# A change to a kernel

A Trainium2 kernel in raw Bass. Each change is traced through the code before it is run; then its result is given, and at the end why.

## The inputs

The reference program's inputs, by name, type and shape:

~~~text
L0_attn_hidden_states: float32 [2, 2048, 256]
L0_attn_Wq: float32 [256, 256]
L0_attn_bq: float32 [256]
L0_attn_Wk: float32 [256, 256]
L0_attn_bk: float32 [256]
L0_attn_Wv: float32 [256, 256]
L0_attn_bv: float32 [256]
L0_ffn_W_r: float32 [256, 256]
L0_ffn_W_k: float32 [256, 256]
L0_ffn_W_v: float32 [256, 256]
L0_ffn_mu_r: float32 [256]
L0_ffn_mu_k: float32 [256]
~~~

## The kernel

This version passes the check below. Parts that the changes do not touch are left out, as marked.

~~~python
import itertools
from contextlib import ExitStack
import numpy as np
import concourse.bass as bass
from concourse import mybir
F32 = mybir.dt.float32
BF16 = mybir.dt.bfloat16
ALU = mybir.AluOpType
ACT = mybir.ActivationFunctionType
AX = mybir.AxisListType
BATCH, SEQ, DIM = 2, 2048, 256
HEADS, HEAD_DIM = 16, 16
PAIRS = HEAD_DIM // 2
P = 128
CHUNKS = DIM // P
TOK = 512
HALF = SEQ // 2
BLOCKS = SEQ // TOK
TILES = SEQ // P
TPB = TOK // P
ALL_HEADS = BATCH * HEADS
LAST = ALL_HEADS - 1
A_GROUPS = BATCH * BLOCKS
PARTS = 3
BAND_GROUPS = [(a, PARTS - a) for a in range(PARTS)]
LOADS = 2 * PARTS
ROWS = sum(reps for _, reps in BAND_GROUPS) * HEAD_DIM
ROWS_M = ROWS + PARTS
VCOLS = 32
SCALE = float(HEAD_DIM) ** -0.5
EPS = 1e-5
DMA = 16
QUAD = 4
QUADS = ALL_HEADS // QUAD
QUAD_ROWS = QUAD * HEAD_DIM
QUAD_STEPS = 6
STACKS = 4
STAGES = 8
UNITS = TILES * BLOCKS
SCORE_BANKS = 3
PV_CREDIT = 2
RING_CREDIT = 2
MAX_UNITS = 2 * TILES
LEAD = 3
EARLY = 2 * LEAD
NEG_CYCLE = TILES - LEAD + 1
CTX_BUFS = 2
R_AHEAD = 2
FLIPS = 4 * 4
POOL_BLOCKS = 2
RECIP_CYCLE = 4
STAT_HEAD, STAT_CYCLE, AGGR_CYCLE = HEADS + 1, 7, 9
FLIP_HEAD, FLIP_CYCLES = HEADS + 8, (6, 10)
MIXED_BUFS = 3
GATE_BUFS = 3
POOL_OUT = BLOCKS
END = A_GROUPS - 1
LATE_TURNS = range(BLOCKS + 1, A_GROUPS)
POOL_LATE = range(BLOCKS + 2, A_GROUPS)
LATE = TPB - 2
def projections():
    for b in range(BATCH):
        first = b * QUADS // BATCH
        yield from (("qk", first, n) for n in range(BLOCKS))
        if b == 0:
            yield from (("v", b, n) for n in range(TILES // 2))
        yield from (("qk", g, n) for g in range(first + 1, first + QUADS // BATCH) for n in range(BLOCKS))
        if b > 0:
            yield from (("v", b, n) for n in range(TILES // 2))
WORK = list(projections())
EARLY_V = BLOCKS + TILES // 2
BEFORE_MAXIMA = EARLY_V + 1
FIRST_ORDER = [0, BLOCKS, 1, BLOCKS + 1, 2, 3]
PLACE = {n: place for place, n in enumerate([*FIRST_ORDER, *range(len(FIRST_ORDER), len(WORK))])}
STORED = {(g, n): s for s, (g, n) in enumerate((g, n) for kind, g, n in WORK if kind == "qk" and g > 0)}
def period_ops(h):
    for kt in range(TILES):
        ops = []
        for u in (2 * kt + EARLY, 2 * kt + EARLY + 1):
            if u < MAX_UNITS:
                if h + 1 <= LAST:
                    ops.append(("max", h + 1, u))
                    if u == MAX_UNITS - 1:
                        ops.append(("cut", h + 1, 0))
            elif h + 2 <= LAST:
                ops.append(("max", h + 2, u - MAX_UNITS))
        if 0 < h < LAST and kt == 0:
            ops.insert(1, ("turn", h - 1, 0))
        if 0 < h < LAST and kt == RECIP_CYCLE:
            ops.append(("recip", h - 1, 0))
        if kt == STAT_CYCLE and 0 <= h - STAT_HEAD < POOL_BLOCKS * TPB:
            ops.insert(1, ("stat", h - STAT_HEAD, 0))
        if kt == AGGR_CYCLE and 0 <= h - STAT_HEAD < POOL_BLOCKS * TPB:
            ops.insert(1, ("aggr", h - STAT_HEAD, 0))
        flip = (h - FLIP_HEAD) * len(FLIP_CYCLES)
        if kt in FLIP_CYCLES and 0 <= flip < POOL_BLOCKS * TPB:
            ops.insert(1, ("flip", flip + FLIP_CYCLES.index(kt), 0))
        yield ops
OPENING = [("max", 0, u) for u in range(MAX_UNITS)] + [("cut", 0, 0)]
OPENING += [("max", 1, 0), ("max", 1, 1), ("neg", 0, 0)] + [("max", 1, u) for u in range(2, EARLY)]
HELD_BACK = (("max", 0, MAX_UNITS - 1), ("max", 1, 1), ("max", 1, 2), ("max", 1, 3), ("max", 1, 4))
def ring_len(ops):
    return sum(kind in ("max", "neg") for kind, _, _ in ops)
RING_BASE = [ring_len(OPENING)]
FIRST_NEG_READ = ring_len(OPENING[:OPENING.index(("neg", 0, 0)) + 1])
for _h in range(ALL_HEADS):
    RING_BASE.append(RING_BASE[_h] + sum(ring_len(_ops) for _ops in period_ops(_h)))
RING_TOTAL = RING_BASE[ALL_HEADS]
def neg_place(h):
    return NEG_CYCLE, BLOCKS - 1 if h < LAST else 0
def item(h, kt, j):
    return h * UNITS + kt * BLOCKS + j + h + (h < LAST and (kt, j) >= neg_place(h + 1))
def neg_item(h):
    return item(h - 1, *neg_place(h)) - 1
def stacked(h):
    return DMA * LOADS * (h // STACKS + 1 + (h % STACKS == 0))
def build(nc, x_tok, x_ch, w_first, w_qk, b_qk, w_v, b_v, w_rkv, mu, cos_t, sin_t, ident, ident_h, out):
    raw_d = nc.dram_tensor("qk_raw", (QUADS, P, SEQ), F32, kind="Internal").ap()
    turned_d = nc.dram_tensor("y_turned_late", (A_GROUPS, CHUNKS * P, TOK), F32, kind="Internal").ap()
    with ExitStack() as ctx:
        def sb(name, shape, dt=F32):
            return ctx.enter_context(nc.sbuf_tensor(name, shape, dt))
        def pb(name, shape):
            return ctx.enter_context(nc.psum_tensor(name, shape, F32))
        def sem(name):
            return ctx.enter_context(nc.semaphore(name))
        v_all = sb("v_all", [P, ALL_HEADS, TILES, HEAD_DIM])
        xz = sb("xz", [P, BATCH * TILES * DIM])
        q_stack = sb("q_stack", [P, STACKS, SEQ], BF16)
        k_stack = sb("k_stack", [P, STACKS, SEQ], BF16)
# ... lines 131 to 135 left out
        id16 = sb("id16", [P, P], BF16)
        w_qk_s = sb("w_qk_s", [P, CHUNKS, QUADS // BATCH * P])
        w_v_s = sb("w_v_s", [P, CHUNKS, DIM])
        b_qk_s = sb("b_qk_s", [P, QUADS // BATCH + 1])
        b_v_s = sb("b_v_s", [P, DIM])
        w_rkv_s = sb("w_rkv_s", [P, 3, CHUNKS, DIM])
# ... lines 142 to 148 left out
        neg_rows = sb("neg_rows", [P, P], BF16)
        zeros = sb("zeros", [P, TILES])
        eps_s = sb("eps_s", [P, TILES])
        minus_half = sb("minus_half", [P, TILES])
        recip = sb("recip", [P, CTX_BUFS, TILES])
        stats = sb("stats", [P, BATCH * TILES, 6])
        moments = sb("moments", [P, BATCH * TILES, 2])
        rstd = sb("rstd", [P, BATCH * TILES])
        rstd2 = sb("rstd2", [P, BATCH * TILES])
        shift = sb("shift", [P, (A_GROUPS - POOL_OUT) * TPB])
        x_s = xz[:, :].rearrange("p (b c t) -> p b c t", b=BATCH, c=CHUNKS)
        z_all = xz[:, :].rearrange("p (t b d) -> p t b d", b=BATCH, d=DIM)
        stage = probs[:, :, :, :].rearrange("p g j t -> p (g j) t")
        cuts = rope[:, 0:3 * SEQ].bitcast(BF16).rearrange("p (b a t) -> p b a t", b=2, a=PARTS)
# ... lines 163 to 167 left out
        def cut(words):
            a = rope[:, taken[0]:taken[0] + words]
            taken[0] += words
            return a
# ... lines 172 to 190 left out
        proj_ps = (*score_ps, pv_ps)
        ring_halves = [ring[:, c * TOK:(c + 1) * TOK] for ring in ring_ps for c in range(2)]
        banks = [proj_ps[n % len(proj_ps)][:, :] for n in range(len(WORK))]
        banks[BLOCKS:2 * BLOCKS] = ring_halves
        turn_ps = ring_ps[0]
        r_ps = [ring_ps[n != 1] for n in range(A_GROUPS)]
        final = item(LAST, TILES - 1, BLOCKS - 1)
        key_ps = [tuple(score_ps[(final - back) % SCORE_BANKS][:, :] for back in (2, 1)) for _ in range(A_GROUPS)]
        key_ps[END - 1] = tuple(ring_halves[0:2])
        last_value_ps = (score_ps[final % SCORE_BANKS], ring_halves[0], ring_halves[1], pv_ps)
        value_ps = (score_ps[final % SCORE_BANKS], pv_ps)
        x_in = [sem(f"x_in{i}") for i in range(A_GROUPS)]
        w_first_in = sem("w_first_in")
        b_first_in = sem("b_first_in")
        x_first_in = sem("x_first_in")
        w_qk_in = sem("w_qk_in")
        w_v_in = sem("w_v_in")
        b_v_in = sem("b_v_in")
        tables_in = [sem(f"tables_in{i}") for i in range(BLOCKS)]
        ident_in = sem("ident_in")
        projected = sem("projected")
        evacuated = sem("evacuated")
        stage_out = [sem(f"stage_out{i}") for i in range(STAGES)]
        quad0_taken = sem("quad0_taken")
        swap_ready = sem("swap_ready")
        raw_in = sem("raw_in")
        products = sem("products")
        rot_ready = sem("rot_ready")
        high_ready = sem("high_ready")
        rest_ready = sem("rest_ready")
        mid_ready = sem("mid_ready")
        low_ready = sem("low_ready")
        quad_step = sem("quad_step")
        quad_ready = sem("quad_ready")
        stack_in = [sem(f"stack_in{i}") for i in range(STACKS)]
        ones_set = sem("ones_set")
        neg_in = [sem(f"neg_in{i}") for i in range(STACKS)]
        scores_ready = sem("scores_ready")
        exps_done = sem("exps_done")
        pv_done = sem("pv_done")
        pv_turned = sem("pv_turned")
        v_aug_ready = sem("v_aug_ready")
        ring_filled = sem("ring_filled")
        ring_freed = sem("ring_freed")
        neg_ready = sem("neg_ready")
        neg_step = sem("neg_step")
        neg_cut = sem("neg_cut")
        recip_ready = sem("recip_ready")
        ctx_ready = sem("ctx_ready")
        x_tok_in = sem("x_tok_in")
        z_ready = sem("z_ready")
        c_in = sem("c_in")
        c_small = sem("c_small")
        stat_step = sem("stat_step")
        moments_ready = sem("moments_ready")
        eps_added = sem("eps_added")
        last_eps = sem("last_eps")
        rstd_ready = sem("rstd_ready")
        rstd2_ready = sem("rstd2_ready")
        y_pool_ready = sem("y_pool_ready")
        flip_ready = sem("flip_ready")
        y_landed = [sem(f"y_landed{n}") for n in range(BLOCKS)]
        y_late_ready = sem("y_late_ready")
        y_pool_late = sem("y_pool_late")
        late_flipped = sem("late_flipped")
        late_out = [sem(f"late_out{n}") for n in LATE_TURNS]
        late_in = [sem(f"late_in{n}") for n in LATE_TURNS]
        y_ready = sem("y_ready")
        y_turned = sem("y_turned")
        y_ch_ready = sem("y_ch_ready")
        edge_ready = sem("edge_ready")
        prev_ready = sem("prev_ready")
        mixed_ready = sem("mixed_ready")
        r_ready = sem("r_ready")
        k_ready = sem("k_ready")
        gate_ready = sem("gate_ready")
        relu_ready = sem("relu_ready")
        key_ready = sem("key_ready")
        kv_ready = sem("kv_ready")
        gated_ready = sem("gated_ready")
        z2_ready = sem("z2_ready")
        out_ready = sem("out_ready")
        last_ready = sem("last_ready")
        last_added = sem("last_added")
        shift_ready = sem("shift_ready")
        act_out = sem("act_out")
        out_done = sem("out_done")
        block = ctx.enter_context(nc.Block())
        def after(eng, signal, count):
            if count > 0:
                eng.wait_ge(signal, count)
        def half_of(i):
            return slice(i * HALF, (i + 1) * HALF)
        def block_of(n):
            return slice(n * TOK, (n + 1) * TOK)
        def z_tile(tile):
            return z_all[:, tile % TILES, tile // TILES, :]
        def z_block(n):
            t = n % BLOCKS * TPB
            return z_all[:, t:t + TPB, n // BLOCKS, :]
        @block.sync
        def _(sp):
            def load_x(n):
                b, t = n // BLOCKS, n % BLOCKS * TOK
                sp.dma_start(x_s[:, b, :, t:t + TOK], x_ch[:, :, n * TOK:(n + 1) * TOK].rearrange("c p t -> p c t"))\
                    .then_inc(x_in[n], DMA)
            def load_part(h, part, t):
                buf, side, row = h % STACKS, h // QUAD % 2, h % QUAD * HEAD_DIM
                q = cuts[row:row + HEAD_DIM, side, :, t]
                k = cuts[QUAD_ROWS + row:QUAD_ROWS + row + HEAD_DIM, side, :, t]
                first = 0
                for a, reps in BAND_GROUPS:
                    rows = slice(first * HEAD_DIM, (first + reps) * HEAD_DIM)
                    first += reps
                    if a == part:
                        sp.dma_start(q_stack[rows, buf, t], q[:, a:a + 1, :].broadcast_to([HEAD_DIM, reps, t.stop - t.start]))\
# ... lines 307 to 311 left out
            def load_stacks(h):
                for part in range(PARTS):
                    yield from load_part(h, part, slice(0, SEQ))
            def store_raw(n):
                _, g, t = WORK[n]
                s = STORED[g, t]
                sp.wait_ge(evacuated, n - BLOCKS + 1)
                sp.dma_start(raw_d[g, :, t * TOK:(t + 1) * TOK], stage[:, s % STAGES, :])\
                    .then_inc(stage_out[s % STAGES], DMA)
            def load_raw(g):
                for n in range(BLOCKS):
                    s = STORED[g, n]
                    sp.wait_ge(stage_out[s % STAGES], (s // STAGES + 1) * DMA)
                if g == 1:
                    sp.wait_ge(low_ready, BLOCKS)
                else:
                    sp.wait_ge(quad_ready, g - 1)
                sp.dma_start(raw, raw_d[g, :, :]).then_inc(raw_in, DMA)
                for e in range(2):
                    sp.dma_start(swapped[e::2, :], raw_d[g, 1 - e::2, :]).then_inc(raw_in, DMA)
            def load_neg(h):
                if h == 0:
                    sp.wait_ge(ring_freed, RING_CREDIT + FIRST_NEG_READ)
                else:
                    sp.wait_ge(exps_done, SCORE_BANKS + neg_item(h) + 1)
                sp.dma_start(q_stack[ROWS:ROWS_M, h % STACKS, :], neg_rows[0:PARTS * TILES, :])\
                    .then_inc(neg_in[h % STACKS], DMA)
            for c, signal in enumerate((x_first_in, x_in[0])):
                sp.dma_start(x_s[:, 0, c, 0:TOK], x_ch[c, :, 0:TOK]).then_inc(signal, DMA)
            def load_tables(n):
                t = block_of(n)
                sp.dma_start(cos_s[:, t], cos_t[:, t]).then_inc(tables_in[n], DMA)
                sp.dma_start(sin_s[:, t], sin_t[:, t]).then_inc(tables_in[n], DMA)
# ... lines 345 to 373 left out
            sp.wait_ge(evacuated, len(WORK) - BLOCKS)
            for b in range(BATCH):
                sp.dma_start(z_all[:, :, b, :], x_tok[b * SEQ:(b + 1) * SEQ, :].rearrange("(t p) d -> p t d", p=P))\
                    .then_inc(x_tok_in, DMA)
            sp.dma_start(w_rkv_s[:, :, :, :], w_rkv.rearrange("w (c p) n -> p w c n", p=P)).then_inc(c_in, DMA)
            sp.dma_start(mu_s[:, :, :], mu).then_inc(c_in, DMA)
            def land(n):
                sp.wait_ge(flip_ready, (n + 1) * TPB)
                after(sp, edge_ready, n if n > 1 else 0)
                src = flipped_y[:, n % 2, :].rearrange("p (m b t) -> p b m t", m=CHUNKS * TPB, t=VCOLS)
                dst = y_ch[:, n % 2].rearrange("p c (q a t) -> p a (c q) t", q=TPB, t=VCOLS)
                for a in range(P // VCOLS):
                    for b in range(P // VCOLS):
                        sp.dma_start(dst[b * VCOLS:(b + 1) * VCOLS, a], src[a * VCOLS:(a + 1) * VCOLS, b])\
                            .then_inc(y_landed[n], DMA)
# ... lines 389 to 413 left out
            for g in range(A_GROUPS - 1):
                if g < POOL_OUT:
                    sp.wait_ge(out_ready, g + 1)
                else:
                    sp.wait_ge(act_out, (g - POOL_OUT + 1) * TPB)
                sp.dma_start(out_t[:, g * TPB:(g + 1) * TPB, :], z_block(g))\
                    .then_inc(out_done, DMA)
            for q in range(LATE, TPB):
                sp.wait_ge(last_ready, q - LATE + 1)
                sp.dma_start(out_t[:, END * TPB + q, :], z_block(END)[:, q]).then_inc(out_done, DMA)
            sp.wait_ge(out_done, DMA * (END + 1 + TPB - LATE))
        @block.tensor
        def _(pe):
            pe.sem_inc(pv_done, PV_CREDIT)
            def project(n):
# ... lines 429 to 434 left out
                if kind == "qk":
                    b, t = a * BATCH // QUADS, i * TOK
                    m = a % (QUADS // BATCH) * P
                    if n == 0:
                        pe.wait_ge(w_first_in, DMA)
# ... lines 440 to 462 left out
            def maximum(k, h, unit):
                pe.wait_ge(ring_freed, k + 1)
                buf, qt, lo = h % STACKS, unit // 2, unit % 2 * 2 * TOK
                if unit == 0:
                    pe.wait_ge(stack_in[buf], stacked(h))
                for c in range(2):
                    for g in range(0, P, VCOLS):
                        mm = pe.matmul(ring_ps[k % 2][g:g + VCOLS, c * TOK:(c + 1) * TOK],
                                       q_stack[0:ROWS, buf, qt * P + g:qt * P + g + VCOLS],
                                       k_stack[0:ROWS, buf, lo + c * TOK:lo + (c + 1) * TOK], start=True, stop=True)
                    if c:
                        mm.then_inc(ring_filled, 1)
                    yield
            def negatives(h, bank):
                pe.wait_ge(neg_cut, h + 1)
                rows = neg_cuts[:, :, :].rearrange("p a t -> p (a t)")
                for g in range(0, PARTS * TILES, VCOLS):
                    top = min(g + VCOLS, PARTS * TILES)
                    mm = pe.matmul(bank[g:top, 0:P], rows[:, g:top], id16[:, :], start=True, stop=True)
                return mm
            def ring_ops(ops, k):
                for kind, h, unit in ops:
                    if kind == "max":
                        yield from maximum(k, h, unit)
                        k += 1
                    elif kind == "neg":
                        pe.wait_ge(ring_freed, k + 1)
                        negatives(h, ring_ps[k % 2]).then_inc(ring_filled, 1)
                        k += 1
                        yield
            def pv(h, kt):
                for j in range(BLOCKS):
                    pe.wait_ge(exps_done, SCORE_BANKS + item(h, kt, j) + 1)
                    mm = pe.matmul(pv_ps[j * VCOLS:(j + 1) * VCOLS, :], v_aug[:, h % 2, kt, :],
                                   probs[:, kt % 2, j, :], start=kt == 0, stop=kt == TILES - 1,
                                   skip_group_check=True)
                mm.then_inc(pv_done, 1)
            def turn(n):
                pe.wait_ge(y_ready, n - BLOCKS + 1)
                if n == BLOCKS:
                    pe.wait_ge(gate_ready, R_AHEAD)
                after(pe, y_ch_ready, n - BLOCKS)
                for c in range(CHUNKS):
                    for q in range(TPB):
                        mm = pe.transpose(turn_ps[:, c * TOK + q * P:c * TOK + (q + 1) * P],
                                          y_blk[n][:, q, c * P:(c + 1) * P], id32[:, :])
                mm.then_inc(y_turned, 1)
# ... lines 510 to 559 left out
            def pv_before(h, kt):
                if kt > 0:
                    if kt == 1:
                        if h == 0:
                            pe.wait_ge(evacuated, len(WORK) - BLOCKS)
                        pe.wait_ge(v_aug_ready, h + 1)
                        after(pe, pv_turned, h)
                    pv(h, kt - 1)
                elif h > 0:
                    pv(h - 1, TILES - 1)
# ... lines 570 to 616 left out
            def last_value():
                pe.wait_ge(key_ready, END + 1)
                for q in range(TPB):
                    if q % (TPB - 1) == 0:
                        pe.wait_ge(gated_ready, 2 * END - 1 + (q > 0))
                    for c in range(CHUNKS):
                        mm = pe.matmul(last_value_ps[q][:, 0:DIM], key_act[:, END % 2, c, q * P:(q + 1) * P],
                                       w_rkv_s[:, 2, c, :], start=c == 0, stop=c == CHUNKS - 1)
                    mm.then_inc(kv_ready, 1)
# ... lines 626 to 640 left out
        def _(act):
            act.dma_start(w_qk_s[:, :, 0:P], w_first).then_inc(w_first_in, DMA)
            act.wait_ge(b_first_in, DMA)
            def take(n):
# ... lines 645 to 650 left out
                else:
                    q = a % (QUADS // BATCH)
                    s = STORED[a, i]
                    after(act, stage_out[s % STAGES], s // STAGES * DMA)
# ... lines 655 to 657 left out
            def cut_high(n):
                t = block_of(n)
                act.wait_ge(rot_ready, n + 1)
                act.activation(cuts[:, 0, 0, t], raw[:, t], ACT.Copy).then_inc(high_ready, 1)
            def cut_mid(n):
                t = block_of(n)
                act.wait_ge(rest_ready, n + 1)
                act.activation(cuts[:, 0, 1, t], raw[:, t], ACT.Copy).then_inc(mid_ready, 1)
# ... lines 666 to 683 left out
            def period(h):
                for kt in range(TILES):
                    act.wait_ge(pv_done, h * TILES + kt + 1)
                    for j in range(BLOCKS):
                        if h < LAST and (kt, j) == neg_place(h + 1):
                            copy_neg(h + 1)
                        n = item(h, kt, j)
                        act.wait_ge(scores_ready, n + 1)
                        act.activation(probs[:, kt % 2, j, :], score_ps[n % SCORE_BANKS][:, :], ACT.Exp,
                                       scale=SCALE).then_inc(exps_done, 1)
            def copy_neg(h):
                n = neg_item(h)
                act.wait_ge(scores_ready, n + 1)
                act.wait_ge(neg_in[(h - 1) % STACKS], ((h - 1) // STACKS + 1) * DMA)
                act.copy(neg_rows[0:PARTS * TILES, :], score_ps[n % SCORE_BANKS][0:PARTS * TILES, 0:P])\
                    .then_inc(exps_done, 1)
# ... lines 700 to 716 left out
            def sigmoid(n):
                act.wait_ge(r_ready, n + 1)
                after(act, gated_ready, 2 * (n - GATE_BUFS + 1))
                act.activation(gate[:, n % GATE_BUFS].rearrange("p t d -> p (t d)"), r_ps[n][:, :], ACT.Sigmoid)\
                    .then_inc(gate_ready, 1)
            def last_sigmoid(half):
                t = slice(2 * half, 2 * half + 2)
                act.wait_ge(r_ready, END + half + 1)
                act.activation(gate[:, END % GATE_BUFS, t].rearrange("p t d -> p (t d)"),
                               r_ps[END][:, half * TOK:(half + 1) * TOK], ACT.Sigmoid).then_inc(gate_ready, 1)
# ... lines 727 to 739 left out
            def finish_tiles(n, count):
                act.wait_ge(shift_ready, n - POOL_OUT + 1)
                first, column = n * TPB, (n - POOL_OUT) * TPB
                for q in range(count):
                    act.activation(z_tile(first + q), z_tile(first + q), ACT.Identity,
                                   bias=shift[:, column + q:column + q + 1],
                                   scale=rstd2[:, first + q:first + q + 1]).then_inc(act_out, 1)
            act.wait_ge(c_small, 1)
            act.wait_ge(ones_set, 2)
# ... lines 749 to 751 left out
            for n in range(A_GROUPS - 1):
# ... lines 753 to 756 left out
                take_key(n + 1)
                if n > POOL_OUT:
                    finish_tiles(n - 1, TPB)
            for half in range(2):
                last_sigmoid(half)
            finish_tiles(END - 1, TPB)
            finish_tiles(END, LATE)
            act.wait_ge(act_out, (END - POOL_OUT) * TPB + LATE)
            act.dma_start(out.rearrange("(t p) d -> p t d", p=P)[:, END * TPB:END * TPB + LATE, :], z_block(END)[:, 0:LATE])\
                .then_inc(out_done, DMA)
        @block.gpsimd
        def _(pool):
            pool.memset(k_stack[ROWS:ROWS_M, :, :], 1.0).then_inc(ones_set, 1)
            pool.wait_ge(ones_set, 1)
            pool.memset(zeros[:, :], 0.0)
            pool.memset(eps_s[:, :], EPS)
            pool.memset(minus_half[:, :], -0.5)
            pool.memset(v_aug[:, :, :, HEAD_DIM + 1:VCOLS], 0.0)
            pool.memset(v_aug[:, :, :, HEAD_DIM:HEAD_DIM + 1], 1.0).then_inc(ones_set, 1)
            pool.wait_ge(ones_set, 2)
            def lay_v(h):
                if h > 1:
                    pool.wait_ge(pv_done, PV_CREDIT + (h - 1) * TILES)
                d = h % HEADS * HEAD_DIM
                pool.tensor_tensor(v_aug[:, h % 2, :, 0:HEAD_DIM], v_all[:, h],
                                   b_v_s[:, d:d + HEAD_DIM].unsqueeze(1).broadcast_to([P, TILES, HEAD_DIM]), ALU.add)\
                    .then_inc(v_aug_ready, 1)
            def cut_maxima(h):
                pool.wait_ge(neg_ready, h + 1)
                pool.tensor_tensor(neg_cuts[:, 0, :], neg_max[:, :], zeros[:, :], ALU.add).then_inc(neg_step, 1)
                pool.wait_ge(neg_step, h * 3 + 1)
                pool.tensor_tensor(neg_rest[:, :], neg_max[:, :], neg_cuts[:, 0, :], ALU.subtract).then_inc(neg_step, 1)
                pool.wait_ge(neg_step, h * 3 + 2)
                pool.tensor_tensor(neg_cuts[:, 1, :], neg_rest[:, :], zeros[:, :], ALU.add).then_inc(neg_step, 1)
                pool.wait_ge(neg_step, h * 3 + 3)
                pool.tensor_tensor(neg_cuts[:, 2, :], neg_rest[:, :], neg_cuts[:, 1, :], ALU.subtract)\
                    .then_inc(neg_cut, 1)
            def add_context(h):
                pool.wait_ge(recip_ready, h + 1)
                after(pool, z_ready, h)
                pool.tensor_tensor(ctx_part[:, :, :], ctx_turn[:, h % CTX_BUFS, :, 0:HEAD_DIM],
                                   recip[:, h % CTX_BUFS].unsqueeze(2).broadcast_to([P, TILES, HEAD_DIM]), ALU.mult)\
                    .then_inc(ctx_ready, 1)
                pool.wait_ge(ctx_ready, h + 1)
                z = z_heads[:, :, h, :]
                pool.tensor_tensor(z, z, ctx_part[:, :, :], ALU.add).then_inc(z_ready, 1)
            def turn_quad(g):
                pool.wait_ge(raw_in, 3 * g * DMA)
                pool.tensor_tensor(raw, raw, cos_s, ALU.mult).then_inc(quad_step, 1)
                pool.tensor_tensor(swapped, swapped, sin_s, ALU.mult).then_inc(quad_step, 1)
            def cut_quad_high(g):
                base = (g - 1) * QUAD_STEPS
                pool.wait_ge(quad_step, base + 2)
                pool.tensor_tensor(raw, raw, swapped, ALU.add).then_inc(quad_step, 1)
                if g > 1:
                    for b in range(STACKS):
                        pool.wait_ge(stack_in[b], stacked((g - 2) * QUAD + b))
                pool.wait_ge(quad_step, base + 3)
                pool.tensor_copy(cuts[:, g % 2, 0, :], raw).then_inc(quad_step, 1)
            def cut_quad_mid(g):
                base = (g - 1) * QUAD_STEPS
                pool.wait_ge(quad_step, base + 4)
                pool.tensor_tensor(raw, raw, cuts[:, g % 2, 0, :], ALU.subtract).then_inc(quad_step, 1)
                pool.wait_ge(quad_step, base + 5)
                pool.tensor_copy(cuts[:, g % 2, 1, :], raw).then_inc(quad_step, 1)
            def cut_quad_low(g):
                pool.wait_ge(quad_step, g * QUAD_STEPS)
                pool.tensor_tensor(cuts[:, g % 2, 2, :], raw, cuts[:, g % 2, 1, :], ALU.subtract).then_inc(quad_ready, 1)
            eps_count = [0]
            def inverse(dst, lo, hi, count, signal):
                pool.wait_ge(moments_ready, count)
                pool.tensor_tensor(dst[:, lo:hi], moments[:, lo:hi, 1], eps_s[:, 0:hi - lo], ALU.add).then_inc(eps_added, 1)
                eps_count[0] += 1
                pool.wait_ge(eps_added, eps_count[0])
                pool.tensor_tensor(dst[:, lo:hi], dst[:, lo:hi], minus_half[:, 0:hi - lo], ALU.pow).then_inc(signal, 1)
            def normalise(n, signal):
                pool.wait_ge(rstd_ready, n + 1)
                for q in range(TPB):
                    tile = n * TPB + q
                    ins = pool.tensor_scalar(y_blk[n][:, q, :], z_tile(tile), moments[:, tile, 0:1],
                                             rstd[:, tile:tile + 1], ALU.subtract, ALU.mult)
                ins.then_inc(signal, 1)
            pool.wait_ge(b_v_in, DMA)
            pool.wait_ge(evacuated, EARLY_V - BLOCKS)
            lay_v(0)
            lay_v(1)
            for tables in tables_in:
                pool.wait_ge(tables, 2 * DMA)
            turn_quad(1)
            cut_quad_high(1)
            cut_quad_mid(1)
            cut_quad_low(1)
            cut_maxima(0)
            pool.wait_ge(evacuated, len(WORK) - BLOCKS)
            pool.wait_ge(x_tok_in, BATCH * DMA)
            z_heads = z_all.rearrange("p t b (h d) -> p t (b h) d", d=HEAD_DIM)
            cut_maxima(1)
            for h in range(ALL_HEADS - 2):
                lay_v(h + 2)
                g = 2 + h // QUAD
                if g < QUADS:
                    if h % QUAD == 0:
                        turn_quad(g)
                    if h % QUAD == 1:
                        cut_quad_high(g)
                    if h % QUAD == 2:
                        cut_quad_mid(g)
                    if h % QUAD == 3:
                        cut_quad_low(g)
                add_context(h)
                for n in range(POOL_BLOCKS):
                    if h == STAT_HEAD + (n + 1) * TPB - 1:
                        inverse(rstd, n * TPB, (n + 1) * TPB, (n + 1) * TPB, rstd_ready)
                        normalise(n, y_pool_ready)
                if h + 2 < LAST:
                    cut_maxima(h + 2)
            add_context(LAST - 1)
            for n in range(POOL_BLOCKS, BLOCKS):
                inverse(rstd, n * TPB, (n + 1) * TPB, (n + 1) * TPB, rstd_ready)
            add_context(LAST)
            for n in range(BLOCKS, A_GROUPS):
                inverse(rstd, n * TPB, (n + 1) * TPB, (n + 1) * TPB, rstd_ready)
                if n in POOL_LATE:
                    normalise(n, y_pool_late)
            def invert_out(lo, hi):
                inverse(rstd2, lo, hi, BATCH * TILES + hi, rstd2_ready)
            for n in range(POOL_OUT):
                invert_out(n * TPB, (n + 1) * TPB)
                pool.wait_ge(rstd2_ready, n + 1)
                for tile in range(n * TPB, (n + 1) * TPB):
                    ins = pool.tensor_scalar(z_tile(tile), z_tile(tile), moments[:, tile, 0:1],
                                             rstd2[:, tile:tile + 1], ALU.subtract, ALU.mult)
                ins.then_inc(out_ready, 1)
            for n in range(POOL_OUT, END):
                invert_out(n * TPB, (n + 1) * TPB)
            for q in range(TPB - 1):
                pool.wait_ge(gated_ready, 2 * END + q + 1)
                pool.tensor_tensor(z_tile(END * TPB + q), gated[:, q], y_blk[END][:, q], ALU.add).then_inc(last_added, 1)
            for lo, hi in ((0, LATE), (LATE, 3)):
                invert_out(END * TPB + lo, END * TPB + hi)
            tile = A_GROUPS * TPB - 1
            pool.wait_ge(last_eps, 1)
            pool.tensor_tensor(rstd2[:, tile:], rstd2[:, tile:], minus_half[:, 0:1], ALU.pow).then_inc(rstd2_ready, 1)
        @block.vector
        def _(dve):
            def turn_block(n):
                t, bank = block_of(n), banks[n]
                dve.wait_ge(projected, PLACE[n] + 1)
                dve.stream_shuffle(swapped[:, t], bank, [lane ^ 1 for lane in range(32)]).then_inc(swap_ready, 1)
                if n == 0:
                    dve.wait_ge(b_first_in, DMA)
                dve.wait_ge(tables_in[n], 2 * DMA)
                dve.scalar_tensor_tensor(raw[:, t], bank, b_qk_s[:, 0:1], cos_s[:, t], ALU.add, ALU.mult)\
                    .then_inc(quad0_taken, 1)
                dve.wait_ge(swap_ready, n + 1)
                dve.scalar_tensor_tensor(swapped[:, t], swapped[:, t], b_qk_s[:, QUADS // BATCH:], sin_s[:, t],
                                         ALU.add, ALU.mult).then_inc(products, 1)
                dve.wait_ge(quad0_taken, n + 1)
                dve.wait_ge(products, n + 1)
                dve.tensor_tensor(raw[:, t], raw[:, t], swapped[:, t], ALU.add).then_inc(rot_ready, 1)
            def cut_rest(n):
                t = block_of(n)
                dve.wait_ge(high_ready, n + 1)
                dve.tensor_tensor(raw[:, t], raw[:, t], cuts[:, 0, 0, t], ALU.subtract).then_inc(rest_ready, 1)
            def cut_low(n):
                t = block_of(n)
                dve.wait_ge(mid_ready, n + 1)
                dve.tensor_tensor(cuts[:, 0, 2, t], raw[:, t], cuts[:, 0, 1, t], ALU.subtract).then_inc(low_ready, 1)
            dve.sem_inc(ring_freed, RING_CREDIT)
            turn_block(0)
            turn_block(1)
            cut_rest(0)
            turn_block(2)
            cut_rest(1)
            cut_low(0)
            cut_low(1)
            turn_block(3)
            cut_rest(2)
            cut_rest(3)
            cut_low(2)
            cut_low(3)
            def ring_reads(ops, k):
                for kind, h, unit in ops:
                    if kind == "cut":
                        dve.wait_ge(ring_freed, RING_CREDIT + k)
                        dve.tensor_reduce(neg_max[:, :], tile_max[:, h % 2], AX.X, ALU.max, negate=True)\
                            .then_inc(neg_ready, 1)
                        if h == LAST:
                            cut_last()
                    elif kind == "turn":
                        turn_context(h)
                    elif kind == "recip":
                        invert_sums(h)
                    elif kind == "stat":
                        dve.wait_ge(z_ready, HEADS)
                        dve.bn_stats(stats[:, h, :], z_tile(h)).then_inc(stat_step, 1)
                    elif kind == "aggr":
                        dve.wait_ge(stat_step, h + 1)
                        dve.bn_aggr(moments[:, h, :], stats[:, h, :]).then_inc(moments_ready, 1)
                    elif kind == "flip":
                        if h % TPB == 0:
# ... lines 958 to 972 left out
            def cut_last():
                dve.wait_ge(neg_ready, LAST + 1)
                dve.wait_ge(neg_cut, LAST)
                dve.tensor_tensor(neg_cuts[:, 0, :], neg_max[:, :], zeros[:, :], ALU.add).then_inc(neg_step, 1)
                dve.wait_ge(neg_step, LAST * 3 + 1)
                dve.tensor_tensor(neg_rest[:, :], neg_max[:, :], neg_cuts[:, 0, :], ALU.subtract).then_inc(neg_step, 1)
                dve.wait_ge(neg_step, LAST * 3 + 2)
                dve.tensor_tensor(neg_cuts[:, 1, :], neg_rest[:, :], zeros[:, :], ALU.add).then_inc(neg_step, 1)
                dve.wait_ge(neg_step, LAST * 3 + 3)
                dve.tensor_tensor(neg_cuts[:, 2, :], neg_rest[:, :], neg_cuts[:, 1, :], ALU.subtract)\
                    .then_inc(neg_cut, 1)
            def turn_context(h):
                dve.wait_ge(pv_done, PV_CREDIT + (h + 1) * TILES)
                after(dve, ctx_ready, h - CTX_BUFS + 1)
                dve.transpose(ctx_turn[:, h % CTX_BUFS].rearrange("p c v -> p (c v)"), pv_ps[:, :]).then_inc(pv_turned, 1)
            def invert_sums(h):
                dve.wait_ge(pv_turned, h + 1)
                dve.reciprocal(recip[:, h % CTX_BUFS], ctx_turn[:, h % CTX_BUFS, :, HEAD_DIM]).then_inc(recip_ready, 1)
            stat_count = [POOL_BLOCKS * TPB]
            def tile_stats(tiles):
                base = stat_count[0]
                stat_count[0] += len(tiles)
                for n, tile in enumerate([*tiles, None]):
                    if tile is not None:
                        dve.bn_stats(stats[:, tile, :], z_tile(tile)).then_inc(stat_step, 1)
                    if n:
                        dve.wait_ge(stat_step, base + n)
                        dve.bn_aggr(moments[:, tiles[n - 1], :], stats[:, tiles[n - 1], :]).then_inc(moments_ready, 1)
            def normalise(n):
                dve.wait_ge(rstd_ready, n + 1)
                for q in range(TPB):
                    tile = n * TPB + q
                    ins = dve.tensor_scalar(y_blk[n][:, q, :], z_tile(tile), moments[:, tile, 0:1],
                                            rstd[:, tile:tile + 1], ALU.subtract, ALU.mult)
                ins.then_inc(y_ready if n >= BLOCKS else y_late_ready, 1)
            def flip(n, q):
                turned = flipped_y[:, n % 2, :].rearrange("p (c q d) -> p q c d", c=CHUNKS, q=TPB)
                dve.transpose(turned[:, q], y_blk[n][:, q, :].rearrange("p (c d) -> p c d", c=CHUNKS))\
                    .then_inc(flip_ready, 1)
            def flip_block(n):
                dve.wait_ge(y_late_ready, n - POOL_BLOCKS + 1)
                dve.wait_ge(y_landed[n - 2], FLIPS * DMA)
                for q in range(TPB):
                    flip(n, q)
            def flip_late(n):
                i = n - LATE_TURNS.start
                if n in POOL_LATE:
                    dve.wait_ge(y_pool_late, n - POOL_LATE.start + 1)
                else:
                    dve.wait_ge(y_ready, n - BLOCKS + 1)
                if i >= 2:
                    dve.wait_ge(late_out[i - 2], P // VCOLS * DMA)
                for q in range(TPB):
                    dve.transpose(late_turned[:, n % 2, q, :], y_blk[n][:, q, :]).then_inc(late_flipped, 1)
            def before_tokens(n):
                dve.wait_ge(y_landed[n], FLIPS * DMA)
                after(dve, mixed_ready, n)
                for w in range(2):
                    for c in range(CHUNKS):
                        ins = dve.tensor_scalar(prev_part[:, w, c, 1:], y_ch[:, n % 2, c, 0:TOK - 1], mu_c[:, w, c:c + 1],
                                                None, ALU.mult)
                ins.then_inc(prev_ready, 1)
            def edge(n):
                after(dve, mixed_ready, n)
                if n % BLOCKS == 0:
                    dve.memset(prev_part[:, :, :, 0], 0.0).then_inc(edge_ready, 1)
                else:
                    last_token = y_ch[:, (n + 1) % 2, :, TOK - 1].unsqueeze(1).broadcast_to([P, 2, CHUNKS])
                    dve.tensor_tensor(prev_part[:, :, :, 0], mu_c[:, :, :], last_token, ALU.mult).then_inc(edge_ready, 1)
            def mix(n):
                dve.wait_ge(prev_ready, n + 1)
                dve.wait_ge(edge_ready, n + 1)
                after(dve, k_ready, n - MIXED_BUFS + 1)
                for w in range(2):
                    for c in range(CHUNKS):
                        ins = dve.scalar_tensor_tensor(mixed[:, n % MIXED_BUFS, w, c, :], y_ch[:, n % 2, c, :],
                                                       mu_s[:, w, c:c + 1], prev_part[:, w, c, :],
                                                       ALU.mult, ALU.add)
                ins.then_inc(mixed_ready, 1)
                if n + 1 < A_GROUPS:
                    edge(n + 1)
            def finish(n, half):
                t = slice(2 * half, 2 * half + 2)
                dve.wait_ge(kv_ready, 2 * n + half + 1)
                dve.wait_ge(gate_ready, n + 1)
                dve.tensor_tensor(gated[:, t].rearrange("p t d -> p (t d)"), value_ps[half][:, :],
                                  gate[:, n % GATE_BUFS, t].rearrange("p t d -> p (t d)"), ALU.mult).then_inc(gated_ready, 1)
                dve.wait_ge(gated_ready, 2 * n + half + 1)
                dve.tensor_tensor(z_block(n)[:, t], gated[:, t], y_blk[n][:, t], ALU.add).then_inc(z2_ready, 1)
            def block_stats(n, half):
                dve.wait_ge(z2_ready, 2 * n + half + 1)
                tile_stats(range(n * TPB + 2 * half, n * TPB + 2 * half + 2))
            def shift_out(lo, hi, inverted):
                dve.wait_ge(rstd2_ready, inverted)
                column = lo - POOL_OUT * TPB
                dve.scalar_tensor_tensor(shift[:, column:column + hi - lo], moments[:, lo:hi, 0], -1.0, rstd2[:, lo:hi],
                                         ALU.mult, ALU.mult).then_inc(shift_ready, 1)
            def normalise_out(lo, hi, inverted):
                dve.wait_ge(rstd2_ready, inverted)
                for tile in range(lo, hi):
                    ins = dve.tensor_scalar(z_tile(tile), z_tile(tile), moments[:, tile, 0:1],
                                            rstd2[:, tile:tile + 1], ALU.subtract, ALU.mult)
                ins.then_inc(last_ready, 1)
            def period(h):
                k = RING_BASE[h]
                for ops in period_ops(h):
                    ring_reads(ops, k)
                    k += ring_len(ops)
            ring_reads(OPENING, 0)
            for h in range(LAST):
                period(h)
            dve.wait_ge(c_in, 2 * DMA)
            dve.tensor_scalar(mu_c[:, :, :], mu_s[:, :, :], -1.0, 1.0, ALU.mult, ALU.add).then_inc(c_small, 1)
            period(LAST)
            dve.wait_ge(c_small, 1)
            edge(0)
            before_tokens(0)
            mix(0)
            turn_context(LAST - 1)
            invert_sums(LAST - 1)
            before_tokens(1)
            mix(1)
            tile_stats(range(POOL_BLOCKS * TPB, TILES))
            for n in range(POOL_BLOCKS, BLOCKS):
                normalise(n)
                flip_block(n)
            before_tokens(2)
            mix(2)
            before_tokens(3)
            turn_context(LAST)
            invert_sums(LAST)
            def halves(step, n):
                for half in range(2):
                    step(n, half)
            def stats_of(n):
                tile_stats(range(n * TPB, (n + 1) * TPB))
            mix(BLOCKS - 1)
            dve.wait_ge(z_ready, ALL_HEADS)
            stats_of(BLOCKS)
            stats_of(BLOCKS + 1)
            normalise(BLOCKS)
            normalise(BLOCKS + 1)
            flip_late(BLOCKS + 1)
            halves(finish, 0)
            stats_of(BLOCKS + 2)
            mix(BLOCKS)
            halves(finish, 1)
            stats_of(BLOCKS + 3)
            flip_late(BLOCKS + 2)
            halves(block_stats, 0)
            mix(BLOCKS + 1)
            halves(finish, 2)
            flip_late(BLOCKS + 3)
            halves(block_stats, 1)
            mix(BLOCKS + 2)
            halves(finish, 3)
            halves(block_stats, 2)
            mix(BLOCKS + 3)
            halves(block_stats, 3)
            for n in range(POOL_OUT, END):
                halves(finish, n)
                halves(block_stats, n)
                shift_out(n * TPB, (n + 1) * TPB, n + 1)
            def gate_tile(q):
                dve.wait_ge(kv_ready, 2 * END + q + 1)
                dve.wait_ge(gate_ready, END + 1 + q // 2)
                dve.tensor_tensor(gated[:, q], last_value_ps[q][:, 0:DIM],
                                  gate[:, END % GATE_BUFS, q], ALU.mult).then_inc(gated_ready, 1)
            first = END * TPB
            gate_tile(0)
            gate_tile(1)
            dve.wait_ge(last_added, 1)
            tile_stats([first])
            gate_tile(2)
            dve.wait_ge(last_added, 2)
            tile_stats([first + 1])
            gate_tile(3)
            dve.wait_ge(gated_ready, 2 * END + TPB)
            dve.tensor_tensor(z_tile(first + 3), gated[:, 3], y_blk[END][:, 3], ALU.add).then_inc(z2_ready, 1)
            dve.wait_ge(last_added, 3)
            tile_stats([first + 2])
            shift_out(first, first + LATE, END + 1)
            dve.wait_ge(z2_ready, 2 * END + 1)
            tile_stats([first + 3])
            dve.wait_ge(moments_ready, 2 * BATCH * TILES)
            dve.tensor_scalar(rstd2[:, first + 3:], moments[:, first + 3:, 1], EPS, None, ALU.add).then_inc(last_eps, 1)
            normalise_out(first + 2, first + 3, END + 2)
            normalise_out(first + 3, first + 4, END + 3)
def rotary_tables():
    inv = np.power(np.float32(10000.0), np.float32(-2.0) * np.arange(PAIRS, dtype=np.float32) / np.float32(HEAD_DIM))
    ang = np.arange(SEQ, dtype=np.float32)[None, :] * inv.astype(np.float32)[:, None]
    cos, sin = np.cos(ang).astype(np.float32), np.sin(ang).astype(np.float32)
    return (np.tile(np.repeat(cos, 2, axis=0), (P // HEAD_DIM, 1)),
            np.tile(np.stack([-sin, sin], axis=1).reshape(HEAD_DIM, SEQ), (P // HEAD_DIM, 1)))
def kernel(**inputs):
    import concourse.bacc as bacc
    from concourse.bass_utils import run_bass_kernel_spmd
    import ml_dtypes
    x = np.asarray(inputs["L0_attn_hidden_states"]).reshape(BATCH * SEQ, DIM)
    wq, wk, wv = (np.asarray(inputs[f"L0_attn_W{n}"]) for n in "qkv")
    bq, bk, bv = (np.asarray(inputs[f"L0_attn_b{n}"]) for n in "qkv")
    quads = [np.arange(q * QUAD_ROWS, (q + 1) * QUAD_ROWS) for q in range(DIM // QUAD_ROWS)]
    cos_t, sin_t = rotary_tables()
    arrays = {
        "x_tok": x,
        "x_ch": np.ascontiguousarray(x.T).reshape(CHUNKS, P, BATCH * SEQ),
        "w_first": np.concatenate([wq[:, quads[0]], wk[:, quads[0]]], axis=1).reshape(CHUNKS, P, P).transpose(1, 0, 2),
        "w_qk": np.concatenate([w[:, q] for q in quads[1:] for w in (wq, wk)], axis=1),
        "b_qk": np.stack([np.concatenate([bq[q], bk[q]]) for q in [*quads, quads[0] ^ 1]], axis=1),
        "w_v": wv,
        "b_v": bv,
        "w_rkv": np.stack([np.asarray(inputs[f"L0_ffn_W_{n}"]).T for n in "rkv"]),
        "mu": np.stack([np.asarray(inputs[f"L0_ffn_mu_{n}"]).reshape(CHUNKS, P) for n in "rk"]).transpose(2, 0, 1),
        "cos_t": cos_t,
        "sin_t": sin_t,
        "ident": np.eye(P, dtype=np.float32),
        "ident_h": np.eye(P, dtype=ml_dtypes.bfloat16),
    }
    arrays = {n: np.ascontiguousarray(a) for n, a in arrays.items()}
    nc = bacc.Bacc("TRN2", target_bir_lowering=False, num_devices=1)
    args = [nc.dram_tensor(n, a.shape, mybir.dt.from_np(a.dtype), kind="ExternalInput").ap()
            for n, a in arrays.items()]
    out = nc.dram_tensor("out", (BATCH * SEQ, DIM), F32, kind="ExternalOutput").ap()
    build(nc, *args, out)
    r = run_bass_kernel_spmd(nc, [arrays], core_ids=[0])
    return r.results[0]["out"].reshape(BATCH, SEQ, DIM)
~~~

## The check

Each version is built for the chip and then run in the instruction-level simulator with its race detector on. The run must end, and the outputs must be finite and agree with the reference within bounds. A version can fail by a data race, a semaphore race, a deadlock, NaN or inf, wrong values, a read of memory that it has not written, or a refusal by the build. The simulator fills memory that was never written with NaN and refuses most reads of bytes that still belong to an earlier tile. The race detector takes semaphore waits and drains, with what follows from them, as order. Queue order serves between TensorE's matmuls and transposes, except in the row-tile case below; on another engine it does not order a compute instruction's write after an earlier compute instruction's read, whatever the distance. It also counts as data races, when nothing orders them, two engines on one PSUM bank and 32-partition quadrant, reads included; two matmuls from different row tiles of one tiling mode into one bank and quadrant; and two Pool instructions in which different Q7 cores both read or both write the same 16 partitions, the cores being counted from each operand's start partition. A wait on an engine's compute instruction covers its earlier compute instructions. Most reads of SBUF or PSUM bytes last written under another tensor's name are refused, padding included.

## Change 1, to the kernel above

~~~diff
--- before.py
+++ after.py
@@ -53,7 +53,7 @@
 FLIP_HEAD, FLIP_CYCLES = HEADS + 8, (6, 10)
 MIXED_BUFS = 3
 GATE_BUFS = 3
-POOL_OUT = BLOCKS
+POOL_OUT = BLOCKS - 1
 END = A_GROUPS - 1
 LATE_TURNS = range(BLOCKS + 1, A_GROUPS)
 POOL_LATE = range(BLOCKS + 2, A_GROUPS)
@@ -244,6 +244,7 @@
         stat_step = sem("stat_step")
         moments_ready = sem("moments_ready")
         eps_added = sem("eps_added")
+        mean_negated = sem("mean_negated")
         last_eps = sem("last_eps")
         rstd_ready = sem("rstd_ready")
         rstd2_ready = sem("rstd2_ready")
@@ -887,13 +888,27 @@
                     ins = pool.tensor_scalar(z_tile(tile), z_tile(tile), moments[:, tile, 0:1],
                                              rstd2[:, tile:tile + 1], ALU.subtract, ALU.mult)
                 ins.then_inc(out_ready, 1)
+            negated = [0]
+            def invert_and_shift(lo, hi):
+                column = lo - POOL_OUT * TPB
+                shifts = shift[:, column:column + hi - lo]
+                pool.wait_ge(moments_ready, BATCH * TILES + hi)
+                pool.tensor_tensor(rstd2[:, lo:hi], moments[:, lo:hi, 1], eps_s[:, 0:hi - lo], ALU.add).then_inc(eps_added, 1)
+                pool.tensor_tensor(shifts, zeros[:, 0:hi - lo], moments[:, lo:hi, 0], ALU.subtract).then_inc(mean_negated, 1)
+                eps_count[0] += 1
+                negated[0] += 1
+                pool.wait_ge(eps_added, eps_count[0])
+                pool.tensor_tensor(rstd2[:, lo:hi], rstd2[:, lo:hi], minus_half[:, 0:hi - lo], ALU.pow).then_inc(rstd2_ready, 1)
+                pool.wait_ge(mean_negated, negated[0])
+                pool.wait_ge(rstd2_ready, POOL_OUT + negated[0])
+                pool.tensor_tensor(shifts, shifts, rstd2[:, lo:hi], ALU.mult).then_inc(shift_ready, 1)
             for n in range(POOL_OUT, END):
-                invert_out(n * TPB, (n + 1) * TPB)
+                invert_and_shift(n * TPB, (n + 1) * TPB)
             for q in range(TPB - 1):
                 pool.wait_ge(gated_ready, 2 * END + q + 1)
                 pool.tensor_tensor(z_tile(END * TPB + q), gated[:, q], y_blk[END][:, q], ALU.add).then_inc(last_added, 1)
-            for lo, hi in ((0, LATE), (LATE, 3)):
-                invert_out(END * TPB + lo, END * TPB + hi)
+            invert_and_shift(END * TPB, END * TPB + LATE)
+            invert_out(END * TPB + LATE, END * TPB + 3)
             tile = A_GROUPS * TPB - 1
             pool.wait_ge(last_eps, 1)
             pool.tensor_tensor(rstd2[:, tile:], rstd2[:, tile:], minus_half[:, 0:1], ALU.pow).then_inc(rstd2_ready, 1)
@@ -1062,11 +1077,6 @@
             def block_stats(n, half):
                 dve.wait_ge(z2_ready, 2 * n + half + 1)
                 tile_stats(range(n * TPB + 2 * half, n * TPB + 2 * half + 2))
-            def shift_out(lo, hi, inverted):
-                dve.wait_ge(rstd2_ready, inverted)
-                column = lo - POOL_OUT * TPB
-                dve.scalar_tensor_tensor(shift[:, column:column + hi - lo], moments[:, lo:hi, 0], -1.0, rstd2[:, lo:hi],
-                                         ALU.mult, ALU.mult).then_inc(shift_ready, 1)
             def normalise_out(lo, hi, inverted):
                 dve.wait_ge(rstd2_ready, inverted)
                 for tile in range(lo, hi):
@@ -1132,7 +1142,6 @@
             for n in range(POOL_OUT, END):
                 halves(finish, n)
                 halves(block_stats, n)
-                shift_out(n * TPB, (n + 1) * TPB, n + 1)
             def gate_tile(q):
                 dve.wait_ge(kv_ready, 2 * END + q + 1)
                 dve.wait_ge(gate_ready, END + 1 + q // 2)
@@ -1151,7 +1160,6 @@
             dve.tensor_tensor(z_tile(first + 3), gated[:, 3], y_blk[END][:, 3], ALU.add).then_inc(z2_ready, 1)
             dve.wait_ge(last_added, 3)
             tile_stats([first + 2])
-            shift_out(first, first + LATE, END + 1)
             dve.wait_ge(z2_ready, 2 * END + 1)
             tile_stats([first + 3])
             dve.wait_ge(moments_ready, 2 * BATCH * TILES)
~~~

### Trace

1. The hunks, in order.
- POOL_OUT goes from BLOCKS (4) to 3. It is a module constant, read by `shift`'s width, SP's output loop, ACT's `finish_tiles` schedule, the Pool tail and the DVE tail.
- A semaphore `mean_negated` is added.
- Pool gains `invert_and_shift`, which writes `rstd2` and `shift` and increments `eps_added`, `mean_negated`, `rstd2_ready` and `shift_ready`. It is called for blocks 3 to 6 and for the first two tiles of block 7. `invert_out` stays for tile 30.
- DVE loses `shift_out`: the definition, the call in the tail loop and the call for block 7.

2. Shift width: `shift = sb("shift", [P, (A_GROUPS - POOL_OUT) * TPB])` is now 5*4 = 20 columns, 16 bytes more per partition. Block 3 uses columns 0 to 3, block 6 uses 12 to 15, and block 7 uses 16 and 17. All indices fit.

3. SP's output loop: g = 0, 1, 2 wait on `out_ready` 1, 2, 3, and Pool's `for n in range(POOL_OUT)` gives exactly three. For g = 3 the wait is `act_out` 4, for g = 6 it is 16. On ACT, `if n > POOL_OUT: finish_tiles(n - 1, TPB)` now fires for n = 4, 5, 6 and finishes blocks 3, 4, 5. Then come block 6 and two tiles of 7, so `act_out` reaches 18, and `(END - POOL_OUT) * TPB + LATE` is 18. These counts agree.

4. New Pool function, operands. Every tensor is in SBUF, fp32 and starts at partition 0, so GpSimd may read all of them and each Q7 core stays on its own 16 partitions. `zeros` and `eps_s` have 16 columns, and four are used. Pool's memsets write `zeros` and `eps_s` at the start, before `ones_set` 2, and `moments` has its DVE writer.

5. New Pool function, order. The pow waits `eps_added, eps_count[0]`, which is incremented in step with the adds. The multiply waits `mean_negated, negated[0]` and `rstd2_ready, POOL_OUT + negated[0]`. The first call comes after three `invert_out` calls, so it needs 3 + 1 = 4, the pow's own increment. For block 6 it needs 7, and for block 7 it needs 8. `invert_out` for tile 30 then makes 9, and the last pow makes 10. DVE waits `normalise_out(first + 2, first + 3, END + 2)` = 9 and END + 3 = 10, which match. `shift_ready` is 1 for block 3, and ACT waits `n - POOL_OUT + 1` = 1. The removed `shift_out` took its `rstd2_ready` wait with it, but the later DVE readers of `rstd2` carry their own waits.

6. The remaining user of POOL_OUT is DVE's tail:
`for n in range(POOL_OUT, END): halves(finish, n); halves(block_stats, n)`.
With 4 it ran blocks 4, 5, 6. With 3 it runs 3, 4, 5, 6. Was block 3 handled earlier? The lines just above the loop still read `halves(finish, 3)` … `mix(BLOCKS + 3)`, `halves(block_stats, 3)`. These use the literal 3 and the diff does not touch them. So block 3 is finished and measured twice.

7. By hand, the semaphore values at the loop's first trip. `halves(finish, 0..3)` has raised `gated_ready` to 8 and `z2_ready` to 8. The second `finish(3, 0)` does:
- `dve.wait_ge(kv_ready, 7)` and `dve.wait_ge(gate_ready, 4)`, both already met by the first pass.
- `tensor_tensor(gated[:, 0:2], value_ps[0], gate[:, 0, 0:2], mult)`, raising `gated_ready` from 8 to 9 on completion.
- `dve.wait_ge(gated_ready, 2 * n + half + 1)` = 7. The count is already 8, so this waits for nothing.
- `tensor_tensor(z_block(3)[:, 0:2], gated[:, 0:2], y_blk[3][:, 0:2], add)`, which reads `gated` as the previous instruction writes it.

Does DVE's queue order that read after the write? The Trainium skill's VectorE page says that the pipeline drain does not make a same-engine read-after-write safe without a semaphore. Between the two instructions only the two already passed counts stand. This is an unordered write and read of `gated` on every schedule. The second half has the same fault: its write raises the count to 10, while its wait is for 8.

8. Is PSUM hit too? After the first `finish(3)`, `gated_ready` is 8 and both `value_ps` halves are released as far as that count tells. `value` on PE is left out in part, so its exact wait cannot be quoted. The DVE side is clear: the repeated read of `value_ps` waits only `kv_ready` 7 or 8, not the 9 and 10 of block 4's matmuls. Nothing printed keeps block 4's writes off the banks while the repeat reads them.

9. The gate buffer: `gate[:, n % GATE_BUFS]` for n = 3 is slot 0, and so is n = 6. `sigmoid(6)` waits `after(act, gated_ready, 2 * (n - GATE_BUFS + 1))` = 8, reached by the first pass. So ACT may write slot 0 while the repeated `finish(3)` reads it, with no count between them. This is a second unordered pair.

10. Block 3's z tiles: Pool's `invert_and_shift(12, 16)` waits `moments_ready` 48, which the first pass's statistics can satisfy. ACT's `finish_tiles(3, 4)` then rewrites tiles 12 to 15, and DVE's repeat writes `z_block(3)` and its `moments` again. The repeated `block_stats(3, half)` waits `z2_ready` 7 and 8, both old values, so `bn_stats` reads z with no wait on the repeated add.

11. Later counts: `gated_ready`, `z2_ready` and `moments_ready` run ahead of the constants by 2, 2 and 4. `finish(4, 0)` waits `gated_ready` 9, already met at 10, so its own write and read of `gated` are unordered as well. Extra increments only loosen waits, so no hang follows from the printed lines. `stat_step` stays consistent through `stat_count`.

12. Weighing. The new Pool arithmetic holds up. The lowered constant also drives DVE's tail loop, which repeats block 3 with counts already met. The certain fault, on any schedule, is the pair on `gated` in step 7. The conflicts on `gate`, `value_ps` and z are possible at about the same time and are of the same kind. Wrong values would come as well, but the race detector should speak first. The forecast is a data race.

Verdict before the run: it fails with a data race (chance of passing: 3 in 100).

### Result

The version failed with a data race.

~~~text
PsumBankConflict: PSUM bank conflict (core 0): DVE READ(score_ps2) and the earlier PE WRITE(score_ps2) both use PSUM bank 2, partitions 0-31, and nothing orders them: the earlier instruction is PE instruction #19176 and engine DVE is only synchronized with PE instructions through #19164.
Prior Instruction I-25252 :  PE Matmult out=[dt.float32@score_ps2_set+256:[[512, 128], [1, 256]]] in=[dt.float32@w_rkv_s_set+1280:[[1536, 128], [1, 256]], dt.float32@rope_set+11904:[[14336, 128], [1, 128]]] start_tensor_calc=False stop_tensor_calc=True tile_size=(128, 128) tile_position=(0, 0)  update:S[kv_ready]++1
Current Instruction I-33765 : DVE TensorTensor wait:S[gate_ready]>=4 out=[dt.float32@rope_set+10240:[[14336, 128], [1, 512]]] in=[dt.float32@score_ps2_set:[[512, 128], [1, 512]], dt.float32@q_stack_set:[[4096, 128], [1, 512]]] op=AluOpType.mult  update:S[gated_ready]++1
~~~

## Trying a fix

Steps 6 and 8 found it: `gate_ready` 4 marks a `finish(3, ...)`, here the repeated first half. It reads `score_ps2`, `value_ps[0]`, against PE #19176, likely block 4's value matmul, while DVE knows PE only through #19164. The tail loop must start at BLOCKS.

~~~diff
--- before.py
+++ after.py
@@ -1140,5 +1140,5 @@
             mix(BLOCKS + 3)
             halves(block_stats, 3)
-            for n in range(POOL_OUT, END):
+            for n in range(BLOCKS, END):
                 halves(finish, n)
                 halves(block_stats, n)
~~~

Block 3 is finished and measured once, so `gated_ready`, `z2_ready` and `moments_ready` match their constants again, and the pairs on `gated`, `gate` and z go too. No count or byte is added. The remaining risk is a hang: ACT now waits for block 3's shift at n = 4, which needs `mix(BLOCKS + 3)` on DVE, whose `prev_ready` producer is left out. It likely comes earlier, so a pass is expected. Chance of passing: 86 in 100.

The patched version passed the check.

The run confirms that the check passes with block 3 finished and measured once, and the feared hang did not come; that part of the forecast guessed at left-out lines. It was not run on a chip. The patch cures the fault, adds no order and gives up nothing of the change.

## Why change 1 failed

The rule, from the check, is that two engines on one PSUM bank and quadrant must be ordered, reads included. Before the change `POOL_OUT = BLOCKS` kept DVE's tail loop clear of the literal calls for blocks 0 to 3.

A chip can meet the fault too: the Trainium skill's PSUM page says overlapping accesses raise an error and that colliding reads mostly return wrong data. Even without an overlap, the repeat could multiply block 4's values into block 3.

The trace in hindsight. The forecast of the trace was right. Step 6 decided it, by asking whether block 3 had already been handled, and step 8 reached the reported pair. Step 8 left PE's `value` wait open because its lines are left out; the failing run confirms that PE did write.

Step 12 ranks the pairs otherwise than that run: it puts the pair on `gated` first and calls the `value_ps` conflict "possible". The PSUM read stands in the multiply, one instruction before the add that reads `gated`, and the message names it.

Step 7 miscounts when it says that two already passed counts stand between the multiply and the add: only the wait on `gated_ready` does, since those on `kv_ready` and `gate_ready` come before the multiply. Its conclusion is unchanged.

Steps 7, 9, 10 and 11 named further unordered pairs. No run shows them, and the patched version lacks them because the repeat is gone.

To carry over. When a constant that bounds several loops is changed, list every loop that uses it and check the neighbouring literal calls for blocks now handled twice or not at all. For a block handled twice, compare each semaphore wait with the count its first pass left behind.
